# Attention and group-norm kernel: shorter start-up and drain, with the last batch's output split between two engines

A Trainium2 kernel in raw Bass, reviewed for correctness before it was run.

## The reference

~~~python
import numpy as np
import jax
import jax.numpy as jnp
def _softmax(x, axis=-1):
    return jax.nn.softmax(x, axis=axis)
def _gelu(x):
    return jax.nn.gelu(x, approximate=True)
def _silu(x):
    return jax.nn.silu(x)
def _sigmoid(x):
    return jax.nn.sigmoid(x)
def _layernorm(x, axis=-1, eps=1e-05):
    m = jnp.mean(x, axis=axis, keepdims=True)
    v = jnp.var(x, axis=axis, keepdims=True)
    return (x - m) / jnp.sqrt(v + eps)
def _scatter_add(tgt, idx, src, axis=0):
    return tgt.at[idx].add(src)
def _segment_sum(src, seg, n):
    return jax.ops.segment_sum(src, seg, n)
kernel_name = 'mk_xattn_seq_d1_seqx_r4_5ea32c'
def setup_inputs(seed: int=0):
    np.random.seed(seed)
    _w = jnp.asarray
    def _rec_inputs():
        import jax
        import jax.numpy as jnp
        _rk = jax.random.key(seed)
        x = -0.000125 + 0.9999 * jax.random.normal(jax.random.fold_in(_rk, 1), (32, 128, 1024), jnp.float32)
        _lenS = 128 - jax.random.randint(jax.random.fold_in(_rk, 7), (32,), 0, max(1, 128 // 4) + 1, jnp.int32)
        _lenS2 = 128 - jax.random.randint(jax.random.fold_in(_rk, 8), (32,), 0, max(1, 128 // 4) + 1, jnp.int32)
        _ctx_4096P = jax.random.normal(jax.random.fold_in(_rk, 11), (32, 16, 1024), jnp.float32)
        _ctx_4096c = jax.random.dirichlet(jax.random.fold_in(_rk, 511), 0.3 * jnp.ones((16,), jnp.float32), (32, 128))
        _ctx_4096t = jnp.einsum('bsk,bkd->bsd', _ctx_4096c, _ctx_4096P)
        _ctx_4096t = _ctx_4096t * jax.lax.rsqrt(jnp.mean(jnp.square(_ctx_4096t)) + 1e-12) * 0.953939
        ctx_4096 = -1.52775e-05 + 0.999936 * (_ctx_4096t + 0.3 * jax.random.normal(jax.random.fold_in(_rk, 611), (32, 128, 1024), jnp.float32))
        return (x, ctx_4096)
    x, ctx_4096 = _rec_inputs()
    def _L0_xattn_setup():
        import jax, jax.numpy as jnp
        import numpy as np
        NUM_HEADS = 8
        EPS = 1e-05
        def _conv1x1(W, b, t):
            return jnp.einsum('oc,bcl->bol', W, t) + b[None, :, None]
        key = jax.random.key(seed)
        ks = jax.random.split(key, 12)
        B, C, E, L = (16, 128, 128, 1024)
        s = lambda k, shape, sc=1.0: jax.random.normal(k, shape, dtype=jnp.float32) * sc
        return {'x': s(ks[0], (B, E, L)), 'y': s(ks[1], (B, C, L)), 'Wq': s(ks[2], (E, C), 0.02), 'bq': jnp.zeros((E,), jnp.float32), 'Wk': s(ks[3], (E, C), 0.02), 'bk': jnp.zeros((E,), jnp.float32), 'Wv': s(ks[4], (E, E), 0.02), 'bv': jnp.zeros((E,), jnp.float32), 'Wo': s(ks[5], (E, E), 0.02), 'bo': jnp.zeros((E,), jnp.float32), 'gn_w': jnp.ones((E,), jnp.float32), 'gn_b': jnp.zeros((E,), jnp.float32)}
    _L0_xattn_all = _L0_xattn_setup()
    _L0_xattn_in = {k: v for k, v in _L0_xattn_all.items() if k in ('Wq', 'bq', 'Wk', 'bk', 'Wv', 'bv', 'Wo', 'bo', 'gn_w', 'gn_b')}
    del _L0_xattn_all
    return {'x': x, 'ctx_4096': ctx_4096, 'L0_xattn_Wq': _L0_xattn_in['Wq'], 'L0_xattn_bq': _L0_xattn_in['bq'], 'L0_xattn_Wk': _L0_xattn_in['Wk'], 'L0_xattn_bk': _L0_xattn_in['bk'], 'L0_xattn_Wv': _L0_xattn_in['Wv'], 'L0_xattn_bv': _L0_xattn_in['bv'], 'L0_xattn_Wo': _L0_xattn_in['Wo'], 'L0_xattn_bo': _L0_xattn_in['bo'], 'L0_xattn_gn_w': _L0_xattn_in['gn_w'], 'L0_xattn_gn_b': _L0_xattn_in['gn_b']}
def reference(x, ctx_4096, L0_xattn_Wq, L0_xattn_bq, L0_xattn_Wk, L0_xattn_bk, L0_xattn_Wv, L0_xattn_bv, L0_xattn_Wo, L0_xattn_bo, L0_xattn_gn_w, L0_xattn_gn_b):
    import jax
    import jax.numpy as jnp
    def _L0_xattn_ref(x, y, Wq, bq, Wk, bk, Wv, bv, Wo, bo, gn_w, gn_b):
        import jax, jax.numpy as jnp
        import numpy as np
        NUM_HEADS = 8
        EPS = 1e-05
        def _conv1x1(W, b, t):
            return jnp.einsum('oc,bcl->bol', W, t) + b[None, :, None]
        B, E, Lx = x.shape
        H = NUM_HEADS
        Dh = E // H
        q = _conv1x1(Wq, bq, y).reshape(B, H, Dh, -1)
        k = _conv1x1(Wk, bk, y).reshape(B, H, Dh, -1)
        v = _conv1x1(Wv, bv, x).reshape(B, H, Dh, Lx)
        scores = jnp.einsum('bhdl,bhel->bhde', q, k) / jnp.sqrt(jnp.float32(E))
        attn = jax.nn.softmax(scores, axis=-1)
        out = jnp.einsum('bhde,bhel->bhdl', attn, v).reshape(B, E, Lx)
        o = _conv1x1(Wo, bo, out) + x
        mu = jnp.mean(o, axis=(1, 2), keepdims=True)
        var = jnp.var(o, axis=(1, 2), keepdims=True)
        o_hat = (o - mu) * jax.lax.rsqrt(var + EPS)
        return o_hat * gn_w[None, :, None] + gn_b[None, :, None]
    x = _L0_xattn_ref(x, ctx_4096, L0_xattn_Wq, L0_xattn_bq, L0_xattn_Wk, L0_xattn_bk, L0_xattn_Wv, L0_xattn_bv, L0_xattn_Wo, L0_xattn_bo, L0_xattn_gn_w, L0_xattn_gn_b)
    return x
_drawn_inputs = setup_inputs
def setup_inputs(seed=0):
    import zlib
    import numpy as np
    out = dict(_drawn_inputs(seed))
    spreads = {'L0_xattn_bq': (0.0, 0.575),
     'L0_xattn_bk': (0.0, 0.575),
     'L0_xattn_bv': (0.0, 0.678),
     'L0_xattn_bo': (0.0, 0.1),
     'L0_xattn_gn_w': (1.0, 0.2),
     'L0_xattn_gn_b': (0.0, 0.1)}
    factors = {'ctx_4096': 4.089, 'L0_xattn_Wq': 2.903, 'L0_xattn_Wk': 2.724}
    for name, (base, spread) in spreads.items():
        noise = np.random.default_rng([zlib.crc32(name.encode()), seed]).standard_normal(out[name].shape)
        drawn = base * np.exp(spread * noise) if base else spread * noise
        out[name] = jnp.asarray(drawn.astype(out[name].dtype))
    for name, factor in factors.items():
        out[name] = (out[name] * factor).astype(out[name].dtype)
    return out
~~~

## The kernel before

This version passed the check below.

~~~python
from contextlib import ExitStack
import concourse.bass as bass
from concourse import mybir
ALU = mybir.AluOpType
ACT = mybir.ActivationFunctionType
F32 = mybir.dt.float32
F32R = mybir.dt.float32r
HEADS = 8
EPS = 1e-5
OFF_HEAD = 1e30
UNROLL = 4
N_CONST = 2
LAGS = 5
def xattn_groupnorm_kernel(nc, x, yT, weights, biases, columns, out):
    B, E, L = x.shape
    C = yT.shape[2]
    P = 128
    assert E == P and C == P and L % (4 * P) == 0 and B % UNROLL == 0
    DH = E // HEADS
    CH = L // P
    HALF = L // 2
    HCH = CH // 2
    HL = 2 * C + 2
    SCALE = float(E) ** -0.5
    with ExitStack() as ctx:
        def sb(name, shape, dt=F32):
            return ctx.enter_context(nc.sbuf_tensor(name, shape, dt))
        def ps(name, shape, dt=F32):
            return ctx.enter_context(nc.psum_tensor(name, shape, dt))
        def sem(name):
            return ctx.enter_context(nc.semaphore(name))
        y_sb = sb("y_sb", [P, UNROLL, CH, C])
        x_sb = sb("x_sb", [P, UNROLL, L])
        out_sb = sb("out_sb", [P, UNROLL, L])
        hl_sb = sb("hl_sb", [P, UNROLL, CH, HL], F32R)
        lsum4 = sb("lsum4", [P, CH // 2, C])
        lsum2 = sb("lsum2", [P, CH // 4, C])
        lsum = sb("lsum", [P, 2, C], F32R)
        b2_sb = sb("b2_sb", [P, C], F32R)
        g_sb = sb("g_sb", [P, C])
        s_sb = sb("s_sb", [P, 1])
        p_sb = sb("p_sb", [P, E])
        sbk_sb = sb("sbk_sb", [P, E])
        sc_sb = sb("sc_sb", [P, E])
        a_sb = sb("a_sb", [P, E])
        r_sb = sb("r_sb", [P, E])
        m_sb = sb("m_sb", [P, 2, E + 1])
        smin = sb("smin", [P, 2])
        zsum = sb("zsum", [P, 2])
        zinv = sb("zinv", [P, 2])
        bn = sb("bn", [P, 2, 2, 6])
        mv = sb("mv", [P, 2, 2])
        mrow = sb("mrow", [P, 2])
        dev = sb("dev", [P, 2])
        vrow = sb("vrow", [P, 2])
        veps = sb("veps", [P, 2])
        rstd = sb("rstd", [P, 2])
        nshift = sb("nshift", [P, 2])
        gain = sb("gain", [P, 2])
        shift = sb("shift", [P, 2])
        w_in = sb("w_in", [P, 4, P])
        wkT, woT, wv = w_in[:, 1, :], w_in[:, 2, :], w_in[:, 3, :]
        wqT = sb("wqT", [P, P])
        ident = sb("ident", [P, P + 1])
        ident_r = sb("ident_r", [P, P], F32R)
        onesn = sb("onesn", [P, P])
        ones_r = sb("ones_r", [P, 2], F32R)
        mask = sb("mask", [P, HEADS, DH])
        rows = sb("rows", [P, 2, E])
        bqB = sb("bqB", [P, E])
        bq_col = sb("bq_col", [P, 1])
        k0 = sb("k0", [P, E])
        cols = sb("cols", [P, 6])
        bkB = rows[:, 1, :]
        bq_raw, bv, bo, gn_w, gn_b = cols[:, 0:1], cols[:, 2:3], cols[:, 3:4], cols[:, 4:5], cols[:, 5:6]
        nhalf = sb("nhalf", [P, 1])
        warm = sb("warm", [P, 1])
        g_ps = ps("g_ps", [P, 512])
        ps_ps = ps("ps_ps", [P, 4, P])
        rm_ps = ps("rm_ps", [P, 512])
        st_ps = ps("st_ps", [P, 512])
        o_ps = ps("o_ps", [P, 2, L])
        p_ps, sc_ps, r_ps, m_ps = ps_ps[:, 0, :], ps_ps[:, 1, :], rm_ps[:, 0:P], rm_ps[:, 256:256 + E + 1]
        mu_ps, var_ps, s_ps = st_ps[:, 0:1], st_ps[:, 8:9], g_ps[:, 2 * C:2 * C + 1]
        y_in = [sem(f"y_in{k}") for k in range(UNROLL)]
        x_in = [sem(f"x_in{k}") for k in range(UNROLL)]
        out_done = [sem(f"out_done{k}") for k in range(UNROLL)]
        w_loaded = sem("w_loaded")
        c_loaded = sem("c_loaded")
        const_pool = sem("const_pool")
        const_dve = sem("const_dve")
        h_ready = sem("h_ready")
        l_ready = sem("l_ready")
        lsum4_ready = sem("lsum4_ready")
        lsum2_ready = sem("lsum2_ready")
        lsum_ready = sem("lsum_ready")
        hl_ready = sem("hl_ready")
        b2_copied = sem("b2_copied")
        g_ready = sem("g_ready")
        g_copied = sem("g_copied")
        s_copied = sem("s_copied")
        p_ready = sem("p_ready")
        p_copied = sem("p_copied")
        sbk_ready = sem("sbk_ready")
        sc_ready = sem("sc_ready")
        smin_ready = sem("smin_ready")
        exp_done = sem("exp_done")
        zinv_ready = sem("zinv_ready")
        a_ready = sem("a_ready")
        r_ready = sem("r_ready")
        r_copied = sem("r_copied")
        m_ready = sem("m_ready")
        m_copied = sem("m_copied")
        o_ready = sem("o_ready")
        bn_done = sem("bn_done")
        mv_ready = sem("mv_ready")
        mrow_ready = sem("mrow_ready")
        mu_ready = sem("mu_ready")
        dev_ready = sem("dev_ready")
        vrow_ready = sem("vrow_ready")
        var_ready = sem("var_ready")
        veps_ready = sem("veps_ready")
        rstd_ready = sem("rstd_ready")
        nshift_ready = sem("nshift_ready")
        gain_ready = sem("gain_ready")
        affine_ready = sem("affine_ready")
        normed = sem("normed")
        def has(t, lag):
            return not isinstance(t, int) or 0 <= t - lag < B
        def exists(t, lag):
            return not isinstance(t, int) or t - lag >= 0
        def late(t):
            return isinstance(t, int) and t > B
        def slot_count(t0, k, lag):
            return t0 * (16 // UNROLL) + 16 * ((k - lag) // UNROLL + 1)
        def pipeline(eng, step, begin=0, first=2 * UNROLL, end=B):
            for t in range(begin, first):
                step(t - t % UNROLL, t % UNROLL)
            with eng.Fori(first, end - UNROLL + 1, UNROLL) as t0:
                for k in range(UNROLL):
                    step(t0, k)
            for t in range(end, B + LAGS):
                step(t - t % UNROLL, t % UNROLL)
        def batch(dram, b):
            return dram[bass.ds(b, 1)].rearrange("a p l -> p (a l)")
        def batch_y(b):
            return yT[bass.ds(b, 1)].rearrange("a (p j) c -> p (a j c)", p=P)
        def y_slot(k):
            return y_sb[:, k, :, :].rearrange("p j c -> p (j c)")
        block = ctx.enter_context(nc.Block())
        @block.sync
        def _(sp):
            for k in range(UNROLL):
                sp.dma_start(y_slot(k), batch_y(k)).then_inc(y_in[k], 16)
            for k in range(UNROLL):
                sp.dma_start(x_sb[:, k, :], batch(x, k)).then_inc(x_in[k], 16)
            def step(t0, k):
                t = t0 + k
                if has(t + UNROLL - 1, 0) and exists(t, 1):
                    ky = (k - 1) % UNROLL
                    sp.wait_ge(l_ready, t * 2)
                    sp.dma_start(y_slot(ky), batch_y(t + UNROLL - 1)).then_inc(y_in[ky], 16)
                if has(t, 0) and exists(t, 4):
                    sp.wait_ge(o_ready, (t - (UNROLL - 1)) * 2)
                    sp.dma_start(x_sb[:, k, :], batch(x, t)).then_inc(x_in[k], 16)
                if has(t, 5):
                    ko = (k - 5) % UNROLL
                    sp.wait_ge(normed, t - 4)
                    sp.dma_start(batch(out, t - 5), out_sb[:, ko, :]).then_inc(out_done[ko], 16)
            pipeline(sp, step, end=B - UNROLL)
            for k in range(UNROLL):
                sp.wait_ge(out_done[k], 16 * (B // UNROLL))
        @block.gpsimd
        def _(pool):
            nc.gpsimd.memset(nhalf[:, :], -0.5).then_inc(const_pool, 1)
            nc.gpsimd.memset(ident[:, 0:P], 0.0).then_inc(const_pool, 1)
            nc.gpsimd.memset(mask[:, :, :], 0.0).then_inc(const_pool, 1)
            pool.wait_ge(const_pool, 3)
            nc.gpsimd.affine_select(out=ident[:, 0:P], in_=ident[:, 0:P], compare_op=ALU.not_equal, fill=1.0,
                                    base=0, pattern=[[-1, P]], channel_multiplier=1).then_inc(const_pool, 1)
            nc.gpsimd.affine_select(out=mask[:, :, :], in_=mask[:, :, :], compare_op=ALU.is_ge, fill=OFF_HEAD,
                                    base=0, pattern=[[-DH, HEADS], [0, DH]], channel_multiplier=1).then_inc(const_pool, 1)
            pool.wait_ge(const_pool, 5)
            nc.gpsimd.affine_select(out=mask[:, :, :], in_=mask[:, :, :], compare_op=ALU.is_ge, fill=OFF_HEAD,
                                    base=DH - 1, pattern=[[DH, HEADS], [0, DH]], channel_multiplier=-1).then_inc(const_pool, 1)
            def step(t0, k):
                t = t0 + k
                h = k % 2
                h1 = 1 - h
                if has(t, 5):
                    pool.wait_ge(dev_ready, t - 4)
                    nc.gpsimd.tensor_tensor(nshift[:, h1:h1 + 1], dev[:, h1:h1 + 1], mv[:, h1, 0:1],
                                            ALU.subtract).then_inc(nshift_ready, 1)
                    pool.wait_ge(veps_ready, t - 4)
                    nc.gpsimd.tensor_tensor(rstd[:, h1:h1 + 1], veps[:, h1:h1 + 1], nhalf[:, :], ALU.pow).then_inc(rstd_ready, 1)
                    pool.wait_ge(rstd_ready, t - 4)
                    nc.gpsimd.tensor_tensor(gain[:, h1:h1 + 1], rstd[:, h1:h1 + 1], gn_w, ALU.mult).then_inc(gain_ready, 1)
                    pool.wait_ge(c_loaded, 16 * N_CONST)
                    pool.wait_ge(nshift_ready, t - 4)
                    pool.wait_ge(gain_ready, t - 4)
                    nc.gpsimd.tensor_scalar(shift[:, h1:h1 + 1], nshift[:, h1:h1 + 1], gain[:, h1:h1 + 1], gn_b,
                                            ALU.mult, ALU.add).then_inc(affine_ready, 1)
                if has(t, 1):
                    low = hl_sb[:, (k - 1) % UNROLL, :, C:2 * C].bitcast(F32)
                    pool.wait_ge(l_ready, t * 2)
                    if exists(t, 2):
                        pool.wait_ge(lsum2_ready, t - 1)
                    nc.gpsimd.tensor_tensor(lsum4[:, :, :], low[:, 0:HCH, :], low[:, HCH:CH, :],
                                            ALU.add).then_inc(lsum4_ready, 1)
                    pool.wait_ge(lsum4_ready, t)
                    if exists(t, 2):
                        pool.wait_ge(lsum_ready, t - 1)
                    nc.gpsimd.tensor_tensor(lsum2[:, :, :], lsum4[:, 0:HCH // 2, :], lsum4[:, HCH // 2:HCH, :],
                                            ALU.add).then_inc(lsum2_ready, 1)
                    pool.wait_ge(lsum2_ready, t)
                    if exists(t, 3):
                        pool.wait_ge(g_ready, t - 2)
                    nc.gpsimd.tensor_tensor(lsum[:, h1, :], lsum2[:, 0, :], lsum2[:, 1, :], ALU.add).then_inc(lsum_ready, 1)
            pool.wait_ge(c_loaded, 16 * N_CONST)
            pipeline(pool, step)
        @block.scalar
        def _(act):
            act.wait_ge(const_pool, 1)
            nc.scalar.activation(warm[:, :], nhalf[:, :], ACT.Exp)
            act.dma_start(rows[:, :, :].rearrange("p v e -> p (v e)"),
                          biases.rearrange("(a v) e -> a (v e)", a=1).broadcast_to([P, 2 * E])).then_inc(c_loaded, 16)
            act.dma_start(cols[:, :], columns).then_inc(c_loaded, 16)
            act.dma_start(w_in[:, :, :].rearrange("p w c -> p (w c)"), weights).then_inc(w_loaded, 16)
            def step(t0, k):
                t = t0 + k
                h = k % 2
                h1 = 1 - h
                if has(t, 3):
                    act.wait_ge(smin_ready, t - 2)
                    nc.scalar.activation(a_sb[:, :], sc_sb[:, :], ACT.Exp, bias=smin[:, h1:h1 + 1], scale=-1.0,
                                         accum_out=zsum[:, h1:h1 + 1]).then_inc(exp_done, 1)
                def round_half(half):
                    chunks = slice(half * HCH, (half + 1) * HCH)
                    nc.scalar.copy(hl_sb[:, k, chunks, 0:C], y_sb[:, k, chunks, :]).then_inc(h_ready, 1)
                if has(t, 0):
                    act.wait_ge(y_in[k], slot_count(t0, k, 0))
                    if exists(t, 4):
                        act.wait_ge(g_ready, t - 3)
                    round_half(0)
                if has(t, 2):
                    if isinstance(t, int) and t == 2:
                        act.wait_ge(c_loaded, 16 * N_CONST)
                    act.wait_ge(s_copied, t - 1)
                    nc.scalar.mul(sbk_sb[:, :], bkB, s_sb[:, :]).then_inc(sbk_ready, 1)
                if has(t, 3):
                    act.wait_ge(r_ready, t - 2)
                    nc.scalar.copy(r_sb[:, :], r_ps).then_inc(r_copied, 1)
                if has(t, 5):
                    ko = (k - 5) % UNROLL
                    act.wait_ge(affine_ready, t - 4)
                    if exists(t, 9):
                        act.wait_ge(out_done[ko], slot_count(t0, k, 9))
                    nc.scalar.activation(out_sb[:, ko, :], o_ps[:, h1, :], ACT.Identity,
                                         bias=shift[:, h1:h1 + 1], scale=gain[:, h1:h1 + 1]).then_inc(normed, 1)
                if has(t, 1):
                    act.wait_ge(hl_ready, t)
                    nc.scalar.copy(b2_sb[:, :], g_ps[:, C:2 * C]).then_inc(b2_copied, 1)
                if has(t, 0):
                    round_half(1)
            pipeline(act, step, first=3 * UNROLL)
        @block.vector
        def _(dve):
            nc.vector.memset(onesn[:, :], 1.0 / E).then_inc(const_dve, 1)
            nc.vector.memset(ones_r[:, :].bitcast(F32), 1.0).then_inc(const_dve, 1)
            nc.vector.memset(hl_sb[:, :, :, 2 * C:HL].bitcast(F32), 1.0).then_inc(const_dve, 1)
            dve.wait_ge(const_pool, 6)
            nc.vector.tensor_copy(ident_r[:, :], ident[:, 0:P]).then_inc(const_dve, 1)
            def value(v):
                return v if isinstance(v, int) else dve.to_reg(v)
            def step(t0, k):
                t = t0 + k
                h = k % 2
                h1 = 1 - h
                if has(t, 4):
                    dve.wait_ge(m_ready, t - 3)
                    nc.vector.tensor_tensor(m_sb[:, h, :], m_ps, ident[:, :], ALU.add).then_inc(m_copied, 1)
                if has(t, 5):
                    dve.wait_ge(mu_ready, t - 4)
                    nc.vector.tensor_tensor(dev[:, h1:h1 + 1], mrow[:, h1:h1 + 1], mu_ps, ALU.subtract).then_inc(dev_ready, 1)
                    dve.wait_ge(dev_ready, t - 4)
                    nc.vector.scalar_tensor_tensor(out=vrow[:, h1:h1 + 1], in0=dev[:, h1:h1 + 1], scalar=dev[:, h1:h1 + 1],
                                                   in1=mv[:, h1, 1:2], op0=ALU.mult, op1=ALU.add).then_inc(vrow_ready, 1)
                if has(t, 3):
                    done = value(t - 2)
                    dve.wait_ge(const_dve, 9)
                    dve.wait_ge(sc_ready, done)
                    nc.vector.tensor_tensor_reduce(out=sc_sb[:, :], in0=sc_ps, in1=k0[:, :], scale=1.0,
                                                   scalar=3e38, op0=ALU.add, op1=ALU.min,
                                                   accum_out=smin[:, h1:h1 + 1]).then_inc(smin_ready, 1)
                def rest_half(b, half):
                    ky = (k + b) % UNROLL
                    chunks = slice(half * HCH, (half + 1) * HCH)
                    dve.wait_ge(h_ready, (t + b) * 2 + 1 + half)
                    nc.vector.tensor_tensor(hl_sb[:, ky, chunks, C:2 * C], y_sb[:, ky, chunks, :],
                                            hl_sb[:, ky, chunks, 0:C].bitcast(F32), ALU.subtract).then_inc(l_ready, 1)
                if has(t, 1):
                    rest_half(-1, 1)
                def inverse_sums():
                    dve.wait_ge(exp_done, t - 2)
                    nc.vector.reciprocal(zinv[:, h1:h1 + 1], zsum[:, h1:h1 + 1]).then_inc(zinv_ready, 1)
                def variance():
                    dve.wait_ge(var_ready, t - 4)
                    nc.vector.tensor_scalar(veps[:, h1:h1 + 1], var_ps, EPS, None, ALU.add).then_inc(veps_ready, 1)
                def gram():
                    dve.wait_ge(g_ready, t - 1)
                    nc.vector.tensor_tensor(g_sb[:, :], g_ps[:, 0:C], b2_sb[:, :].bitcast(F32), ALU.add).then_inc(g_copied, 1)
                    nc.vector.tensor_copy(s_sb[:, :], s_ps).then_inc(s_copied, 1)
                def statistics():
                    dve.wait_ge(o_ready, (t - 4) * 2 + 1)
                    nc.vector.bn_stats(bn[:, h, 0, :], o_ps[:, h, 0:HALF])
                    dve.wait_ge(o_ready, (t - 3) * 2)
                    nc.vector.bn_stats(bn[:, h, 1, :], o_ps[:, h, HALF:L]).then_inc(bn_done, 1)
                def query_product():
                    dve.wait_ge(s_copied, t - 1)
                    dve.wait_ge(p_ready, t - 1)
                    nc.vector.scalar_tensor_tensor(out=p_sb[:, :], in0=bqB[:, :], scalar=s_sb[:, :],
                                                   in1=p_ps, op0=ALU.mult, op1=ALU.add).then_inc(p_copied, 1)
                if has(t, 5) and late(t):
                    variance()
                if has(t, 3):
                    inverse_sums()
                if has(t, 5) and not late(t):
                    variance()
                if has(t, 3):
                    dve.wait_ge(zinv_ready, t - 2)
                    nc.vector.tensor_scalar(a_sb[:, :], a_sb[:, :], zinv[:, h1:h1 + 1], None, ALU.mult).then_inc(a_ready, 1)
                if has(t, 2):
                    gram()
                if has(t, 2) and late(t):
                    query_product()
                if has(t, 4):
                    statistics()
                if has(t, 2) and not late(t):
                    query_product()
                if has(t, 4):
                    done = value(t - 3)
                    dve.wait_ge(c_loaded, 16 * N_CONST)
                    dve.wait_ge(bn_done, done)
                    nc.vector.bn_aggr(mv[:, h, :], bn[:, h, :, :].rearrange("p a b -> p (a b)")).then_inc(mv_ready, 1)
                    dve.wait_ge(mv_ready, t - 3)
                    nc.vector.tensor_tensor(mrow[:, h:h + 1], m_sb[:, h, E:E + 1], mv[:, h, 0:1],
                                            ALU.add).then_inc(mrow_ready, 1)
                if has(t, 0):
                    rest_half(0, 0)
            step(0, 0)
            step(0, 1)
            dve.wait_ge(w_loaded, 16)
            nc.vector.tensor_scalar(wqT[:, :], w_in[:, 0, :], -SCALE, None, ALU.mult).then_inc(const_dve, 1)
            dve.wait_ge(c_loaded, 16 * N_CONST)
            nc.vector.tensor_scalar(bqB[:, :], rows[:, 0, :], -SCALE, None, ALU.mult).then_inc(const_dve, 1)
            nc.vector.tensor_scalar(bq_col[:, :], bq_raw, -SCALE * L, None, ALU.mult).then_inc(const_dve, 1)
            nc.vector.tensor_copy(ident[:, P:P + 1], bo).then_inc(const_dve, 1)
            dve.wait_ge(const_dve, 8)
            nc.vector.scalar_tensor_tensor(out=k0[:, :], in0=bkB, scalar=bq_col[:, :],
                                           in1=mask[:, :, :].rearrange("p h d -> p (h d)"),
                                           op0=ALU.mult, op1=ALU.add).then_inc(const_dve, 1)
            pipeline(dve, step, begin=2)
        @block.tensor
        def _(pe):
            pe.wait_ge(const_dve, 4)
            def product(dst, lhsT, rhs, start=True, stop=True, **more):
                return nc.tensor.matmul(dst, lhsT, rhs, start=start, stop=stop, **more)
            def step(t0, k):
                t = t0 + k
                h = k % 2
                h1 = 1 - h
                def products_of_x(half):
                    cols_of = slice(half * HALF, (half + 1) * HALF)
                    product(o_ps[:, h, cols_of], m_sb[:, h, 0:E], x_sb[:, k, cols_of]).then_inc(o_ready, 1)
                def variance():
                    pe.wait_ge(vrow_ready, t - 4)
                    product(var_ps, onesn[:, :], vrow[:, h1:h1 + 1]).then_inc(var_ready, 1)
                def query_product():
                    pe.wait_ge(g_copied, t - 1)
                    if exists(t, 3):
                        pe.wait_ge(smin_ready, t - 2)
                    product(p_ps, g_sb[:, :], wqT[:, :]).then_inc(p_ready, 1)
                def softmax_product():
                    pe.wait_ge(a_ready, t - 2)
                    if exists(t, 4):
                        pe.wait_ge(m_copied, t - 3)
                    product(r_ps, a_sb[:, :], woT).then_inc(r_ready, 1)
                def mean():
                    pe.wait_ge(mrow_ready, t - 3)
                    if exists(t, 5):
                        pe.wait_ge(veps_ready, t - 4)
                    product(mu_ps, onesn[:, :], mrow[:, h:h + 1]).then_inc(mu_ready, 1)
                if has(t, 5) and late(t):
                    variance()
                if has(t, 4):
                    pe.wait_ge(m_copied, t - 3)
                    pe.wait_ge(x_in[k], slot_count(t0, k, 4))
                    if exists(t, 6):
                        pe.wait_ge(normed, t - 5)
                    products_of_x(0)
                if has(t, 5) and not late(t):
                    variance()
                if has(t, 2):
                    pe.wait_ge(b2_copied, t - 1)
                    product(g_ps[:, 0:C], b2_sb[:, :], ident_r[:, :], start=False, skip_group_check=True)
                    pe.wait_ge(lsum_ready, t - 1)
                    product(g_ps[:, 2 * C:HL], lsum[:, h, :], ones_r[:, :], start=False,
                            skip_group_check=True).then_inc(g_ready, 1)
                if has(t, 3) and late(t):
                    softmax_product()
                if has(t, 2) and late(t):
                    query_product()
                if has(t, 4):
                    products_of_x(1)
                if has(t, 2) and not late(t):
                    query_product()
                if has(t, 3) and not late(t):
                    softmax_product()
                if has(t, 1):
                    kg = (k - 1) % UNROLL
                    pe.wait_ge(l_ready, t * 2)
                    if exists(t, 2):
                        pe.wait_ge(s_copied, t - 1)
                    for c in range(CH):
                        mm = product(g_ps[:, 0:HL], hl_sb[:, kg, c, 0:C], hl_sb[:, kg, c, :],
                                     start=(c == 0), stop=(c == CH - 1))
                    mm.then_inc(hl_ready, 1)
                if has(t, 3):
                    pe.wait_ge(r_copied, t - 2)
                    product(m_ps[:, 0:E], wv, r_sb[:, :])
                    product(m_ps[:, E:E + 1], r_sb[:, :], bv).then_inc(m_ready, 1)
                if has(t, 4) and not late(t):
                    mean()
                if has(t, 2):
                    pe.wait_ge(p_copied, t - 1)
                    pe.wait_ge(sbk_ready, t - 1)
                    product(sc_ps, p_sb[:, :], wkT, stop=False)
                    product(sc_ps, wqT[:, :], sbk_sb[:, :], start=False).then_inc(sc_ready, 1)
                if has(t, 4) and late(t):
                    mean()
            step(0, 0)
            step(0, 1)
            pe.wait_ge(w_loaded, 16)
            pe.wait_ge(c_loaded, 16 * N_CONST)
            pe.wait_ge(const_dve, 9)
            pipeline(pe, step, begin=2)
_INS = ['x', 'ctx', 'weights', 'biases', 'columns']
_OUTS = [((32, 128, 1024), 'float32')]
def kernel(x, ctx_4096, L0_xattn_Wq, L0_xattn_bq, L0_xattn_Wk, L0_xattn_bk, L0_xattn_Wv, L0_xattn_bv,
           L0_xattn_Wo, L0_xattn_bo, L0_xattn_gn_w, L0_xattn_gn_b):
    import numpy as _np
    import concourse.bacc as _bacc
    from concourse import mybir as _mybir
    from concourse.bass_utils import run_bass_kernel_spmd as _run
    Wq, Wk, Wv, Wo = (_np.asarray(w) for w in (L0_xattn_Wq, L0_xattn_Wk, L0_xattn_Wv, L0_xattn_Wo))
    laid_out = {
        "x": _np.asarray(x),
        "ctx": _np.swapaxes(_np.asarray(ctx_4096), 1, 2),
        "weights": _np.concatenate([Wq.T, Wk.T, Wo.T, Wv], axis=1),
        "biases": _np.stack([_np.asarray(v) for v in (L0_xattn_bq, L0_xattn_bk)]),
        "columns": _np.stack([_np.asarray(v) for v in (L0_xattn_bq, L0_xattn_bk, L0_xattn_bv, L0_xattn_bo,
                                                       L0_xattn_gn_w, L0_xattn_gn_b)], axis=1),
    }
    nc = _bacc.Bacc("TRN2", target_bir_lowering=False, num_devices=1)
    arrays, args = {}, []
    for name in _INS:
        a = _np.ascontiguousarray(laid_out[name])
        arrays[f"in_{name}_dram"] = a
        args.append(nc.dram_tensor(f"in_{name}_dram", a.shape, _mybir.dt.from_np(a.dtype), kind="ExternalInput").ap())
    for i, (shape, dtype) in enumerate(_OUTS):
        dt = _mybir.dt.from_np(_np.dtype(dtype))
        args.append(nc.dram_tensor(f"out_{i}_dram", shape, dt, kind="ExternalOutput").ap())
    xattn_groupnorm_kernel(nc, *args)
    r = _run(nc, [arrays], core_ids=[0])
    got = tuple(r.results[0][f"out_{i}_dram"] for i in range(len(_OUTS)))
    return got[0]
~~~

## The change

The change shortens the two ends of the software pipeline. At the start, weights load first, the first two contexts are rounded without waiting on the Gram product, and the tensor engine waits only for the constant it uses. At the end, the special drain order is kept for one step. The final normalisation is also split, with ScalarE writing the first half and VectorE the second, and each half is stored by its own DMA as soon as it is ready.

~~~diff
--- before.py
+++ after.py
@@ -124,14 +124,17 @@
         nshift_ready = sem("nshift_ready")
         gain_ready = sem("gain_ready")
         affine_ready = sem("affine_ready")
         normed = sem("normed")
+        normed_dve = sem("normed_dve")
         def has(t, lag):
             return not isinstance(t, int) or 0 <= t - lag < B
         def exists(t, lag):
             return not isinstance(t, int) or t - lag >= 0
         def late(t):
-            return isinstance(t, int) and t > B
+            return isinstance(t, int) and t == B + 2
+        def last(t):
+            return isinstance(t, int) and t == B + LAGS - 1
         def slot_count(t0, k, lag):
             return t0 * (16 // UNROLL) + 16 * ((k - lag) // UNROLL + 1)
         def pipeline(eng, step, begin=0, first=2 * UNROLL, end=B):
             for t in range(begin, first):
@@ -162,15 +165,21 @@
                     sp.dma_start(y_slot(ky), batch_y(t + UNROLL - 1)).then_inc(y_in[ky], 16)
                 if has(t, 0) and exists(t, 4):
                     sp.wait_ge(o_ready, (t - (UNROLL - 1)) * 2)
                     sp.dma_start(x_sb[:, k, :], batch(x, t)).then_inc(x_in[k], 16)
-                if has(t, 5):
+                if last(t):
+                    ko = (k - 5) % UNROLL
+                    for half, done in ((0, normed), (1, normed_dve)):
+                        part = slice(half * HALF, (half + 1) * HALF)
+                        sp.wait_ge(done, B if half == 0 else 1)
+                        sp.dma_start(batch(out, B - 1)[:, part], out_sb[:, ko, part]).then_inc(out_done[ko], 16)
+                elif has(t, 5):
                     ko = (k - 5) % UNROLL
                     sp.wait_ge(normed, t - 4)
                     sp.dma_start(batch(out, t - 5), out_sb[:, ko, :]).then_inc(out_done[ko], 16)
             pipeline(sp, step, end=B - UNROLL)
             for k in range(UNROLL):
-                sp.wait_ge(out_done[k], 16 * (B // UNROLL))
+                sp.wait_ge(out_done[k], 16 * (B // UNROLL + (k == (B - 1) % UNROLL)))
         @block.gpsimd
         def _(pool):
             nc.gpsimd.memset(nhalf[:, :], -0.5).then_inc(const_pool, 1)
             nc.gpsimd.memset(ident[:, 0:P], 0.0).then_inc(const_pool, 1)
@@ -221,12 +230,12 @@
         @block.scalar
         def _(act):
             act.wait_ge(const_pool, 1)
             nc.scalar.activation(warm[:, :], nhalf[:, :], ACT.Exp)
+            act.dma_start(w_in[:, :, :].rearrange("p w c -> p (w c)"), weights).then_inc(w_loaded, 16)
             act.dma_start(rows[:, :, :].rearrange("p v e -> p (v e)"),
                           biases.rearrange("(a v) e -> a (v e)", a=1).broadcast_to([P, 2 * E])).then_inc(c_loaded, 16)
             act.dma_start(cols[:, :], columns).then_inc(c_loaded, 16)
-            act.dma_start(w_in[:, :, :].rearrange("p w c -> p (w c)"), weights).then_inc(w_loaded, 16)
             def step(t0, k):
                 t = t0 + k
                 h = k % 2
                 h1 = 1 - h
@@ -254,14 +263,18 @@
                     ko = (k - 5) % UNROLL
                     act.wait_ge(affine_ready, t - 4)
                     if exists(t, 9):
                         act.wait_ge(out_done[ko], slot_count(t0, k, 9))
-                    nc.scalar.activation(out_sb[:, ko, :], o_ps[:, h1, :], ACT.Identity,
+                    part = slice(0, HALF if last(t) else L)
+                    nc.scalar.activation(out_sb[:, ko, part], o_ps[:, h1, part], ACT.Identity,
                                          bias=shift[:, h1:h1 + 1], scale=gain[:, h1:h1 + 1]).then_inc(normed, 1)
+                early = isinstance(t, int) and t < 2
+                if has(t, 0) and early:
+                    round_half(1)
                 if has(t, 1):
                     act.wait_ge(hl_ready, t)
                     nc.scalar.copy(b2_sb[:, :], g_ps[:, C:2 * C]).then_inc(b2_copied, 1)
-                if has(t, 0):
+                if has(t, 0) and not early:
                     round_half(1)
             pipeline(act, step, first=3 * UNROLL)
         @block.vector
         def _(dve):
@@ -330,13 +343,11 @@
                     dve.wait_ge(zinv_ready, t - 2)
                     nc.vector.tensor_scalar(a_sb[:, :], a_sb[:, :], zinv[:, h1:h1 + 1], None, ALU.mult).then_inc(a_ready, 1)
                 if has(t, 2):
                     gram()
-                if has(t, 2) and late(t):
-                    query_product()
                 if has(t, 4):
                     statistics()
-                if has(t, 2) and not late(t):
+                if has(t, 2):
                     query_product()
                 if has(t, 4):
                     done = value(t - 3)
                     dve.wait_ge(c_loaded, 16 * N_CONST)
@@ -346,8 +357,14 @@
                     nc.vector.tensor_tensor(mrow[:, h:h + 1], m_sb[:, h, E:E + 1], mv[:, h, 0:1],
                                             ALU.add).then_inc(mrow_ready, 1)
                 if has(t, 0):
                     rest_half(0, 0)
+                if last(t):
+                    ko = (k - 5) % UNROLL
+                    dve.wait_ge(affine_ready, B)
+                    dve.wait_ge(out_done[ko], slot_count(t0, k, 9))
+                    nc.vector.tensor_scalar(out_sb[:, ko, HALF:L], o_ps[:, h1, HALF:L], gain[:, h1:h1 + 1],
+                                            shift[:, h1:h1 + 1], ALU.mult, ALU.add).then_inc(normed_dve, 1)
             step(0, 0)
             step(0, 1)
             dve.wait_ge(w_loaded, 16)
             nc.vector.tensor_scalar(wqT[:, :], w_in[:, 0, :], -SCALE, None, ALU.mult).then_inc(const_dve, 1)
@@ -407,13 +424,11 @@
                     product(g_ps[:, 2 * C:HL], lsum[:, h, :], ones_r[:, :], start=False,
                             skip_group_check=True).then_inc(g_ready, 1)
                 if has(t, 3) and late(t):
                     softmax_product()
-                if has(t, 2) and late(t):
-                    query_product()
                 if has(t, 4):
                     products_of_x(1)
-                if has(t, 2) and not late(t):
+                if has(t, 2):
                     query_product()
                 if has(t, 3) and not late(t):
                     softmax_product()
                 if has(t, 1):
@@ -428,22 +443,20 @@
                 if has(t, 3):
                     pe.wait_ge(r_copied, t - 2)
                     product(m_ps[:, 0:E], wv, r_sb[:, :])
                     product(m_ps[:, E:E + 1], r_sb[:, :], bv).then_inc(m_ready, 1)
-                if has(t, 4) and not late(t):
+                if has(t, 4):
                     mean()
                 if has(t, 2):
                     pe.wait_ge(p_copied, t - 1)
                     pe.wait_ge(sbk_ready, t - 1)
                     product(sc_ps, p_sb[:, :], wkT, stop=False)
                     product(sc_ps, wqT[:, :], sbk_sb[:, :], start=False).then_inc(sc_ready, 1)
-                if has(t, 4) and late(t):
-                    mean()
             step(0, 0)
             step(0, 1)
             pe.wait_ge(w_loaded, 16)
             pe.wait_ge(c_loaded, 16 * N_CONST)
-            pe.wait_ge(const_dve, 9)
+            pe.wait_ge(const_dve, 5)
             pipeline(pe, step, begin=2)
 _INS = ['x', 'ctx', 'weights', 'biases', 'columns']
 _OUTS = [((32, 128, 1024), 'float32')]
 def kernel(x, ctx_4096, L0_xattn_Wq, L0_xattn_bq, L0_xattn_Wk, L0_xattn_bk, L0_xattn_Wv, L0_xattn_bv,
~~~

## The check

The check is the build for the chip, then a run in the instruction-level simulator with its race detector on. The run must end, and the outputs must be finite and agree with the reference within bounds. The ways it can end:

A. it passes
B. a data race: two accesses to the same memory (SBUF, PSUM or DRAM) that nothing orders, a PSUM bank conflict among them
C. a semaphore race: a wait that different increments can meet, or an increment or clear that is not ordered with a wait and can change what the wait sees
D. deadlock or hang: instructions wait on each other for ever, whether the build finds the cycle, the simulator stops, or the run times out
E. NaN or inf turns up in an output or on the way
F. wrong values: finite, but they differ from the reference by more than the check allows
G. a read of memory that was never written or still holds another tile's data, or an access out of bounds
H. the build refuses the kernel: no space, an operand or instruction that the hardware rules do not allow, or a check of the builder such as low-precision accumulation
I. the chip stops the program with an error

## The review, before the run

**Last step, t = 36 (k = 0, h1 = 1, ko = 3).** This is batch 31.
- ScalarE reads `o_ps[:, 1, 0:512]` and VectorE reads `o_ps[:, 1, 512:1024]`. The four other PSUM tensors are one 2 KiB bank each and `o_ps` is four, so each half is a whole bank. The Trainium skill's PSUM page makes two engines on one bank and quadrant a collision; here the banks differ. PE has no work left that touches `o_ps`.
- VectorE already passed `dve.wait_ge(o_ready, (t - 3) * 2)` = 64 at t = 35, so the data is there.
- `gain` and `shift` come from the pool. `dve.wait_ge(affine_ready, B)` needs 32, the final count. The pool waited on `gain_ready` before the `shift` instruction, so `gain` is covered too.
- The writes to `out_sb[:, 3, ...]` are disjoint. The previous user of the slot is batch 27, and `slot_count(36, 0, 9)` = 144 + 16·(−3+1) = 112 = 7·16, covering batches 3 to 27. Both engines wait for it.

**`normed`, `normed_dve`, `out_done`.** ScalarE still increments `normed` 32 times, and SP waits for 32 and then for `normed_dve` ≥ 1. `out_done[3]` receives 7 whole stores plus two halves, 9·16 = 144. The final wait is 16·(8 + True) = 144 for k = 3 and 128 for the rest.

Two half stores may be in flight on one semaphore, but only the full total is waited on after that. The first half's store can increment before VectorE's wait for 112. However, it is issued only after ScalarE passed the same 112 wait and incremented `normed`, so it cannot stand in for batch 27.

**Drain order.** `late` now holds only at t = 34.
- t = 33 (lags 2–5): PE runs x-product half 0 [29], variance [28], Gram completion [31], x-product half 1 [29], query [31], softmax product [30], m [30], mean [29], scores [31]. VectorE runs m copy, dev/vrow, min, inverse, variance, scale, gram, statistics, query, mrow. Statistics needs `o_ready` 60, which PE gives before the query product. Mean needs `mrow_ready` 30, whose predecessors are all earlier on PE. There is no cycle.
- t = 34 (lags 3–5): variance is first on PE and precedes `inverse_sums` on VectorE. The softmax product needs `a_ready` 32, which needs from PE only `sc_ready` 32, `var_ready` 30 and signals that PE gives before them. Safe.
- t = 35: x-product half 0 [31] waits for `normed` ≥ 30, given by ScalarE at t = 34. Variance [30] needs `vrow_ready` 31, issued before VectorE's statistics. Safe.
- t = 36: variance [31] needs `vrow_ready` 32, which needs `mu_ready` 32 from t = 35. Safe.

**Shared buffers under the new order.**
- `st_ps`: mean waits for `mrow_ready` and the previous `veps_ready`, and variance waits for `vrow_ready`. This is a serial chain in either order.
- `rm_ps`: softmax product after `m_copied`, m product after `r_copied`. Serial.
- `ps_ps`: query product after `smin_ready`, scores after `p_copied`. Serial.
- `a_sb`: exp [31] follows scores [31], which on PE follows softmax product [30] at t = 33. Safe.
- `gain`, `shift`, `mv`, `dev` at parity distance 2: ordered through `pe.wait_ge(normed, t - 5)` before the x-products, independent of `late`.

**Start-up.** `const_dve` is incremented only by VectorE, in order, and the fifth increment is `wqT`. PE reads `onesn`, `ones_r`, the ones columns, `ident_r` and `wqT`, never `bqB`, `bq_col`, `k0` or `ident`. VectorE keeps its own waits of 8 and 9 for those. `w_loaded` and `c_loaded` are still waited on separately.

At t = 1 ScalarE rounds half 1 before the `b2_sb` copy. `h_ready` still counts 1, 2, 3, 4 in the order `rest_half` expects, `y_in[1]` was already waited on, and slots 0 and 1 have no earlier reader.

**Build and numerics.** The new `tensor_scalar` has one PSUM input and two fp32 pointer scalars, which the VectorE rules allow. It computes o·gain + shift, the same as the Identity activation. `batch(out, B - 1)[:, part]` is a plain column slice of a [128, 1024] view.

**Least trust:** `dve.wait_ge(out_done[ko], ...)`, because the first half's store may run ahead of it. The order through ScalarE closes this.

Chances: A 0.91, B 0.03, C 0.03, D 0.01, E 0.00, F 0.01, G 0.00, H 0.01, I 0.00.
Forecast: A

## The result

The version passed the check.

## Which parts matter

Each of these was run through the same check:

- the change without its part at lines 166 to 172 (from `if has(t, 5):`) of the kernel before: failed with a data race ("RaceCondition: Single-core race (core 0) / READ(out_sb) without proper synchronization with prior op WRITE(out_sb) which is DVE instruction #554, but this READ is only synchronized with DVE instructions through #553. The current op is SDMA packets on HWDGE queue of SP (qSPDynamicHW) engines 0,1,2,3,4,5,6,7,8,9,10,11,12,13,14,15 (#95 on engine 0). / Prior Instruction I-1256 : DVE TensorScalarPtr wait:S[out_done3]>=112 out=[dt.float32@out_sb_set+3584:[[4096, 128], [1, 512]]] in=[dt.float32@o_ps_set+1536:[[2048, 128], [1, 512]], dt.float32@gain_set+1:[[2, 1")
- the change without its part at lines 350 to 415 (from `step(0, 0)`) of the kernel before: deadlocked ("DeadlockException: Deadlock detected! / simulate(): machine quiescent with 5 timeline(s) still parked — deadlock: /   core 0 I-1739: parked on SemWait { wait: SyncWait { sync_type: semaphore, id: 97, ant_name: Some("barrier_Pool_Activation_PE_DVE_SP_release"), wait_mode: sem_ge_imm, wait_value: Some(1), wait_reg: None }, receive_overhead_ns: 4 }")

## Why

The version passed, so every wait in it was met and the race detector found no unordered pair. Two runs with a part left out show two of the links that carry the split of the last batch.

**Store of the second half.** At t = 36, `ko` = (0 − 5) % 4 = 3. ScalarE writes `out_sb[:, 3, 0:512]` and VectorE writes `out_sb[:, 3, 512:1024]`. SP waits for `normed` at 32 before the first store and for `normed_dve` at 1 before the second.

Without the store split and its final count, SP keeps `sp.wait_ge(normed, t - 4)` and stores the whole row. That run failed with a race: the store reads `out_sb` while the write by VectorE is unordered with it. The printed operand is `out_sb_set+3584`, which is 3·1024 + 512, slot 3's second half. Its input `o_ps_set+1536` is 1024 + 512, half 1 of `h1` = 1. ScalarE's count says nothing about VectorE's write.

**The increment of `normed_dve`.** In SP's stream the waiter is the second pass of the loop in step 36, before its final `out_done` waits. The only increment ends VectorE's step 36. The run that left out lines 350 to 415 dropped that instruction, so SP's wait can never be met, and the run deadlocked. The one wait printed is on an end barrier named for all five engines. That SP is the engine that never arrives is read from the code, as the message does not show SP's wait.

The same part also holds PE's query-product edit, which changes no order. `has(t, 2)` ends at t = 33 and `late` holds only at 34.

**Reuse of slot 3.** VectorE waits on `out_done[ko]` for `slot_count(36, 0, 9)` = 144 − 32 = 112, the seven stores up to batch 27. The first half's new store may raise the same semaphore early. It is issued only after ScalarE passed the same wait for 112, so it cannot stand in for batch 27. The race report confirms the value: `wait:S[out_done3]>=112`.

**Final count.** Slot 3 gets seven whole stores and two halves, 9·16 = 144. The final wait asks 16·(8 + 1) for k = 3 and 128 for the others. A wait left at 128 could end before the last half landed (not run).

**PSUM.** Each half of `o_ps[:, 1, :]` is 512 fp32 values, one 2 KiB bank. The other four PSUM tensors take one bank each and `o_ps` takes four, which fills the eight banks, so `o_ps` starts on a bank boundary. The two engines then read different banks. A split elsewhere would put both in one bank (not run).

**Affine operands.** The pool waits on `gain_ready` before writing `shift`, so `affine_ready` at 32 covers both for VectorE.

**Start-up.** PE waits for `const_dve` at 5. The fifth increment is `wqT`, and PE reads none of the constants of increments six to nine. VectorE keeps its own waits of 8 and 9. At t = 1 the early `round_half(1)` still takes `h_ready` through 3 and 4 in order.

**Not settled.** No run isolates the new `late`, the wait of 5, the weight load order or the early rounding. They rest on the pass, on the counts above and on the review's trace of the drain order. No run shows whether the change saves time.

## On a chip

The simulator pass leaves open whether ScalarE and VectorE reading `o_ps` at the same time stay clear of a bank collision on silicon. The code puts the halves in separate banks, and the Trainium skill's "PSUM — Partial Sum Buffer" reports clean runs for accesses to different banks. No chip run and no timing is shown.

## The review in hindsight

The review forecast a pass, and it passed. The deciding step was the arithmetic for the last step: `slot_count(36, 0, 9)` = 112, `out_done[3]` = 144, and SP waiting on `normed_dve` before the second store. The race report from the run without the split store prints the same slot, half and count of 112.

It gave least trust to `dve.wait_ge(out_done[ko], ...)` and closed it through ScalarE's own wait. That argument holds, though no run left out that wait alone. The links the runs show to be needed are SP's separate wait and the increment that meets it. The review named the wait but not the increment.

The bank argument holds, since the five PSUM tensors fill the eight banks exactly. One point was thinner: the review traced the drain order without saying that, under the new `late`, the dropped `late` conditions on the query product and the mean change nothing. `has(t, 2)` is false at t = 34, and at t = 34 no score product stands between the two places for the mean.

## What to carry to other kernels

When one engine's work is split between two, check that every reader of the result is ordered after each writer whose part it reads. One count left from the single-writer version let the store race with the second half. A new semaphore needs its increment to run wherever its wait runs; without the increment this kernel deadlocked. When a store is split into several DMAs, recount the final total and check whether an early increment could satisfy someone else's wait.
